# A change to a kernel

A Trainium2 kernel in raw Bass. Each change is traced through the code before it is run; then its result is given, and at the end why.

## The inputs

From the reference program:

~~~python
kernel_name = 'mk_cond_seq_d2_seqx_r2_7add1e'
~~~

The reference program's inputs, by name, type and shape:

~~~text
x: float32 [8, 512, 512]
cond_1024: float32 [8, 512]
L0_cond_w_proj: float32 [1024, 512]
L0_cond_b_proj: float32 [1024]
L0_cond_rms_weight: float32 [512]
L1_cond_w_norm1: float32 [512]
L1_cond_t1_w1: float32 [512, 512]
L1_cond_t1_b1: float32 [512]
L1_cond_t1_w2: float32 [512, 1024]
L1_cond_t1_b2: float32 [1024]
L1_cond_w_norm2: float32 [512]
L1_cond_t2_w1: float32 [512, 512]
L1_cond_t2_b1: float32 [512]
L1_cond_t2_w2: float32 [512, 1024]
L1_cond_t2_b2: float32 [1024]
L1_cond_wq: float32 [512, 512]
L1_cond_bq: float32 [512]
L1_cond_wk: float32 [512, 512]
L1_cond_bk: float32 [512]
L1_cond_wv: float32 [512, 512]
L1_cond_bv: float32 [512]
L1_cond_wo: float32 [512, 512]
L1_cond_bo: float32 [512]
L1_cond_w_gate: float32 [512, 2048]
L1_cond_w_up: float32 [512, 2048]
L1_cond_w_down: float32 [2048, 512]
~~~

## The kernel

This version passes the check below. Parts that the changes do not touch are left out, as marked.

~~~python
from contextlib import ExitStack
import concourse.bass as bass
from concourse import mybir
ALU = mybir.AluOpType
ACT = mybir.ActivationFunctionType
F32 = mybir.dt.float32
F16 = mybir.dt.float16
AX_X = mybir.AxisListType.X
P = 128
B, S, D = 8, 512, 512
H, HD = 16, 32
F = 2048
TT = S // P
KT = D // P
# ... lines 15 to 17 left out
W_SCALE = 256.0
SQRT_D = float(D) ** 0.5
UNSCALE = 1.0 / W_SCALE
# ... lines 21 to 24 left out
VW = 2 * HD + 1
def bank_turns(pre, front, back):
# ... lines 27 to 30 left out
    def if_back(steps):
        return steps if back else []
    steps = qkv(1) + if_back([("wo", t) for t in range(TT)]) + qkv(2) + qkv(3) + if_back([("g", 0), ("u", 0)]) + stack(3)
    steps += if_back([(p, f) for f in range(1, FA) for p in "gu"] + [("dn", 0, 0), ("dn", 0, 1)])
    if pre:
        steps += [("n1", k) for k in range(KT)]
    steps += if_back([("dn", 0, 2), ("dn", 0, 3)] + [(p, f) for f in range(FA, FT) for p in "gu"] + [("dn", 1, 0)])
    if front:
        steps += [("mt",)]
    steps += if_back([("dn", 1, t) for t in range(1, TT)])
    if pre:
        steps += [("qkv", 0, m) for m in "qkv"]
    return {step: n for n, step in enumerate(steps)}
class Body:
    def __init__(self, before=(), it=None, pre=None, front=None, back=None):
        self.pre, self.front, self.back = pre, front, back
        self.turns = bank_turns(*(s is not None for s in (pre, front, back)))
        self.before, self.it = before, it
        self.starting = front is None and pre is not None
        self.filling = back is None and front is not None
# ... lines 51 to 56 left out
        before = sum(Body.count(turns, k) for turns in self.before)
# ... lines 58 to 64 left out
def bodies(engine, program):
# ... lines 66 to 69 left out
    before = [start.turns, first.turns]
    with engine.Fori(0, B - 2) as it:
        loop = Body(before, it, pre=it + 2, front=it + 1, back=it)
        program(loop)
    before = before + [loop.turns] * (B - 2)
    last_front = Body(before, front=B - 1, back=B - 2)
    program(last_front)
    program(Body(before + [last_front.turns], back=B - 1))
class Residual:
    def __init__(self, nc, sb, sem):
        self.nc = nc
        self.xin = sb("xin", [P, TT, D], F32)
# ... lines 82 to 87 stand in the diff
        self.eps_d = sb("eps_d", [P, 2, TT], F32)
        self.x_in, self.rows_in, self.half_set = sem("x_in"), sem("rows_in"), sem("half_set")
        self.sq, self.inv_pre, self.inv_ready = ([sem(f"{s}{i}") for i in range(3)] for s in ("sq", "inv_pre", "inv_ready"))
# ... lines 91 to 96 left out
        nc.gpsimd.memset(self.eps_d[:, 1, :], 1e-5 * D).then_inc(self.half_set, 1)
        pool.wait_ge(self.half_set, 3)
    def load(self, pool, w, scratch, seq, first):
# ... lines 100 to 105 stand in the diff
        for t in range(TT):
            ready(t)
            self.nc.scalar.activation(self.junk, src[:, t, :], ACT.Square, accum_out=self.ssq[:, i, t:t + 1]).then_inc(self.sq[i], 1)
            act.wait_ge(self.sq[i], seq * TT + t + 1)
    def inverse(self, pool, i, seq):
        ssq = self.ssq[:, i, :]
        pool.wait_ge(self.sq[i], seq * TT + TT)
        self.nc.gpsimd.tensor_tensor(ssq, ssq, self.eps_d[:, min(i, 1), :], ALU.add).then_inc(self.inv_pre[i], 1)
        pool.wait_ge(self.inv_pre[i], seq + 1)
        self.nc.gpsimd.tensor_tensor(self.inv[:, i, :], ssq, self.half[:, :], ALU.pow).then_inc(self.inv_ready[i], 1)
    def modulate(self, dve, seq, part):
# ... lines 117 to 121 left out
        for t in range(TT):
            if part == 0:
                self.nc.vector.scalar_tensor_tensor(out=xin[:, t, :], in0=xin[:, t, :], scalar=self.inv[:, 0, t:t + 1], in1=rows[:, 0, :],
                                                    op0=ALU.mult, op1=ALU.mult).then_inc(self.x1a, 1)
            else:
                dve.wait_ge(self.x1a, seq * TT + t + 1)
                self.nc.vector.tensor_tensor(xin[:, t, :], xin[:, t, :], rows[:, 1, :], ALU.add).then_inc(self.x1_ready, 1)
    def save(self, sp, scratch, seq):
        sp.wait_ge(self.x1_ready, seq * TT + TT)
        sp.dma_start(scratch["x1"][seq], self.xin[:, :, :]).then_inc(self.x1_saved, 16)
    def normalise(self, act, i, seq, src):
# ... lines 133 to 135 left out
        for t in range(TT):
            self.nc.scalar.activation(self.xin[:, t, :], src[:, t, :], ACT.Copy, scale=self.inv[:, i, t:t + 1]).then_inc(self.xn_ready[i - 1], 1)
    def first_squares(self, act, seq):
        self.squares(act, 0, seq, self.xin, lambda t: act.wait_ge(self.x_in, seq * 16 + 16))
    def second_squares(self, act, seq):
        self.squares(act, 1, seq, self.xin, lambda t: act.wait_ge(self.x1_ready, seq * TT + t + 1))
def prepare(nc, ctx, w, res, scratch):
    def sb(name, shape, dt=F32):
        return ctx.enter_context(nc.sbuf_tensor(name, shape, dt))
    def sem(name):
        return ctx.enter_context(nc.semaphore(name))
    stage = res["wdn"][:, :, :, :].rearrange("p i f n -> p (i f n)").bitcast(F32).rearrange("p (m k n) -> p m k n", m=4, k=KT)
    cond = sb("p_cond", [B, D])
    cond_t = sb("p_cond_t", [P, KT, B])
    wp = sb("p_wp", [P, 8, 512])
    tern = sb("p_tern", [P, 8, 512], F16)
    tern_t = sb("p_tern_t", [P, KT, 1024], F16)
    pick = sb("p_pick", [P, H], F16)
    absum = sb("p_absum", [P, 1])
    mean = sb("p_mean", [P, 1])
    wscale = sb("p_wscale", [P, 1])
    cmax = sb("p_cmax", [B, 1])
    cinv = sb("p_cinv", [B, 1])
    cfac = sb("p_cfac", [B, 1])
    cint = cond
    cint16 = sb("p_cint16", [B, D], F16)
    cint_t = sb("p_cint_t", [P, KT, B], F16)
    bproj = sb("p_bproj", [B, 1024])
    rmsw = sb("p_rmsw", [B, D])
    emb = sb("p_emb", [B, 1024])
    ones = sb("p_ones", [P, P])
    w1 = sb("p_w1", [P, 2, KT, 512])
    w2 = sb("p_w2", [P, 2, KT, 1024])
    vecs = sb("p_vecs", [P, 2, 4 * KT])
    b1, b2, wn = vecs[:, :, 0:KT], vecs[:, :, KT:3 * KT], vecs[:, :, 3 * KT:4 * KT]
# ... lines 171 to 177 stand in the diff
    ps_e = ctx.enter_context(nc.psum_tensor("p_ps_e", [P, 2, 512], F32))
    ps_s = ctx.enter_context(nc.psum_tensor("p_ps_s", [P, 512], F32))
# ... lines 180 to 182 left out
    small, wp_in, w12_in = sem("p_small"), sem("p_wp_in"), [sem("p_w12_in0"), sem("p_w12_in1")]
    consts_in = sem("p_consts_in")
    v = sem("p_vector_step")
    abs_done, tr_done, tr_free = sem("p_abs_done"), sem("p_tr_done"), sem("p_tr_free")
    sum_done, emb_done, emb_out = sem("p_sum_done"), sem("p_emb_done"), sem("p_emb_out")
# ... lines 188 to 212 stand in the diff
        pool.dma_start(wp[:, :, :], w["w_proj"].rearrange("(r p) c -> p r c", p=P)).then_inc(wp_in, 16)
        pool.dma_start(cond[:, :], w["cond"]).then_inc(small, 16)
        pool.dma_start(bproj[:, :], w["b_proj"].rearrange("(o n) -> o n", o=1).to_broadcast([B, 1024])).then_inc(small, 16)
        pool.dma_start(rmsw[:, :], w["rms_weight"].rearrange("(o n) -> o n", o=1).to_broadcast([B, D])).then_inc(small, 16)
        pool.dma_start(cond_t[:, :, :], w["cond_t"]).then_inc(small, 16)
# ... lines 218 to 255 stand in the diff
        def first_layer(i):
            pe.wait_ge(small, 16 * 5)
            pe.wait_ge(w12_in[i], 32)
            if i:
                pe.wait_ge(y_used, 1)
            for m in range(KT):
                for k in range(KT):
                    mm = nc.tensor.matmul(ps_m[:, m * B:(m + 1) * B], w1[:, i, k, m * P:(m + 1) * P], cond_t[:, k, :],
                                          start=(k == 0), stop=(k == KT - 1))
            mm.then_inc(mlp1, 1)
        def second_layer(i):
            pe.wait_ge(h_ready, i + 1)
            for m in range(8):
                for k in range(KT):
                    mm = nc.tensor.matmul(ps_m[:, 64 + m * B:64 + (m + 1) * B], w2[:, i, k, m * P:(m + 1) * P], z[:, k, :],
# ... lines 271 to 296 stand in the diff
        n_step = [0]
        def then(ins):
            n_step[0] += 1
            ins.then_inc(v, 1)
            dve.wait_ge(v, n_step[0])
        def split_lo(m):
# ... lines 303 to 325 stand in the diff
                                    b1[:, i, :].rearrange("p (k o) -> p k o", o=1).to_broadcast([P, KT, B]), ALU.add).then_inc(z_ready, 1)
        def silu(i):
            dve.wait_ge(sil, i + 1)
            nc.vector.tensor_scalar(ez[:, :, :], ez[:, :, :], 1.0, None, ALU.add).then_inc(mods_ready, 1)
            dve.wait_ge(mods_ready, 2 * i + 1)
            nc.vector.reciprocal(ez[:, :, :], ez[:, :, :]).then_inc(sil_inv, 1)
            dve.wait_ge(sil_inv, i + 1)
            dve.wait_ge(z_ready, i + 1)
            nc.vector.tensor_tensor(z[:, :, :], z[:, :, :], ez[:, :, :], ALU.mult).then_inc(h_ready, 1)
        def modulations(i):
            dve.wait_ge(mlp2, i + 1)
            nc.vector.tensor_tensor(y[:, :, :], ps_m[:, 64:64 + 8 * B].rearrange("p (k b) -> p k b", b=B),
                                    b2[:, i, :].rearrange("p (k o) -> p k o", o=1).to_broadcast([P, 8, B]), ALU.add).then_inc(y_used, 1)
            dve.wait_ge(y_used, 2 * i + 1)
# ... lines 340 to 350 stand in the diff
        nc.vector.tensor_scalar(cinv[:, :], cinv[:, :], 127.0, None, ALU.mult).then_inc(bias_hi, 1)
        dve.wait_ge(bias_hi, 3)
        then(nc.vector.tensor_scalar(cint[:, :], cond[:, :], cinv[:, 0:1], magic, ALU.mult, ALU.add))
        nc.vector.tensor_scalar(cint[:, :], cint[:, :], -magic, -128.0, ALU.add, ALU.max).then_inc(bias_hi, 1)
# ... lines 355 to 367 stand in the diff
                                           in1=bproj[:, c * 512:(c + 1) * 512], op0=ALU.mult, op1=ALU.add).then_inc(v, 1)
        dve.wait_ge(v, 15)
        nc.vector.scalar_tensor_tensor(out=emb[:, 0:D], in0=emb[:, 0:D], scalar=1.0, in1=rmsw[:, :],
# ... lines 371 to 385 stand in the diff
    def sb(name, shape, dt=F32):
        return ctx.enter_context(nc.sbuf_tensor(name, shape, dt))
    def sem(name):
        return ctx.enter_context(nc.semaphore(name))
    wq, wdn, ident16, ident32 = res["wqkvo"], res["wdn"], res["ident16"], res["ident32"]
    rope, kT, v, brow, bones = res["rope"], res["kT"], res["v"], res["brow"], res["bones"]
    bank_free, pair_free, pv_free, stored = res["bank_free"], res["pair_free"], res["pv_free"], res["stored"]
    steps = res["residual"]
# ... lines 394 to 400 stand in the diff
    wgu = sb("wgu", [P, WRING, 2, 2, KT, P], F16)
    acts = sb("acts", [P, 2, 512])
    hf = sb("hf", [P, 2, 512])
    hT = sb("hT", [P, 2, FB, S], F16)
    den = sb("den", [P, TT, H])
    rden = sb("rden", [P, TT, H])
    front = sb("front", [P, 2, 2, TT * S], F16)
# ... lines 408 to 413 left out
    mrow = sb("mrow", [P, S], F16)
# ... lines 415 to 417 left out
    pv = pvb[:, 0:TT * VW].rearrange("p (t c) -> p t c", t=TT)
    hT_flat = hT[:, :, :, :].rearrange("p i f s -> p (i f s)")
    stage = [wgu[:, :, :, :, :, :].rearrange("p s g i k n -> p (s g i k n)").bitcast(F32), hT_flat[:, 0:4096].bitcast(F32)]
    parts_out = [hT_flat[:, 4096:8192].rearrange("p (i n) -> p i n", i=2), nxb[:, :, :, :].rearrange("p i k n -> p i (k n)")]
# ... lines 422 to 429 stand in the diff
            return [wdn[:, i, 4 * c:4 * c + 4, :] for i in range(2)], stage[n % 2].rearrange("p (f n) -> p f n", f=4)
        return [parts_out[n % 2][:, i, :] for i in range(2)], stage[n % 2]
# ... lines 432 to 438 stand in the diff
    x1_in = sem("x1_in")
    nx_ready = [sem("nx_ready0"), sem("nx_ready1")]
# ... lines 441 to 447 left out
    h_hi, h_ready = sem("h_hi"), sem("h_ready")
    PARTS = [(0, 0), (0, 1), (1, 0)]
# ... lines 450 to 456 stand in the diff
            n, c = body.turn("n1", k)
            return bank[n][:, :], bank_filled[n], bank_free[n], c
# ... lines 459 to 462 left out
    def _(sp):
        def program(body):
            n_, f_, b = body.pre, body.front, body.back
            def weights(f):
# ... lines 467 to 469 left out
                sp.wait_ge(bank_filled[n], c)
                sp.dma_start(wgu[:, f % WRING, :, :, :, :], scratch["gu"][(f + WRING) % FT]).then_inc(wgu_in[f % WRING], 16)
            def store(t):
                n, c = body.turn("dn", 1, t)
                sp.wait_ge(bank_free[n], c + 1)
                sp.dma_start(out[b, t * P:(t + 1) * P, :], x2[:, t, :]).then_inc(stored, 16)
            def stage_unit(n):
# ... lines 477 to 482 left out
                sp.dma_start(unit_parts(n)[1], src).then_inc(staged[n % 2], 16)
            def unit_done(n):
                sp.wait_ge(unit_lo, n + 1)
                kind, g, c = units[n]
                if kind == "gu":
                    for i in range(2):
                        dst = scratch["gu"][:, :, g, i, c, :].rearrange("f p n -> p f n")
                        sp.dma_start(dst, unit_parts(n)[0][i].rearrange("p (f n) -> p f n", f=FT)).then_inc(kept[n % 2], 16)
                if n + 2 < len(units):
                    stage_unit(n + 2)
            if b is not None:
                for f in range(FT):
                    if f == FA - 1 and n_ is not None:
                        steps.save(sp, scratch, n_)
# ... lines 497 to 500 left out
            elif body.filling:
                for n in [*UNITS_TOKENS.values(), *UNITS_MAX.values()]:
                    if n == UNITS_MAX[FIRST_NORM[1] + 2]:
                        steps.save(sp, scratch, n_)
                    unit_done(n)
            if f_ is not None:
                n, c = body.turn("mt")
                sp.wait_ge(bank_free[n], c + 1)
                sp.dma_start(qT[96:128, :, :], mrow[96:128, :].rearrange("p (o s) -> p o s", o=1).to_broadcast([32, H, S])).then_inc(mrow_in, 16)
            if b is not None:
                for t in range(TT):
                    store(t)
                if f_ is not None:
                    sp.wait_ge(stored, (b + 1) * 16 * TT + 1)
# ... lines 515 to 521 stand in the diff
                for f in range(WRING):
                    sp.dma_start(wgu[:, f, :, :, :, :], scratch["gu"][f]).then_inc(wgu_in[f], 16)
        bodies(sp, program)
        sp.wait_ge(stored, 16 * TT * B + 1)
    @block.gpsimd
    def _(pool):
        def program(body):
            n_, f_, b = body.pre, body.front, body.back
            if b is not None:
                steps.inverse(pool, 2, b)
                pool.wait_ge(nx_ready[1], b * KT + KT)
            elif f_ is not None:
                pool.wait_ge(nx_ready[0], f_ * KT + KT)
# ... lines 535 to 543 stand in the diff
        bodies(pool, program)
    @block.tensor
    def _(pe):
        def program(body):
# ... lines 548 to 558 left out
            def project(step, lhs, rhs, steps, bias=None, wait=None, only=None):
# ... lines 560 to 562 left out
                if bias is not None:
                    nc.tensor.matmul(bank[n][:, :], bones[:, bias, :], brow[:, :], start=True, stop=False)
                for k in range(steps) if only is None else range(*only):
                    if wait is not None:
                        wait(k)
                    for p, q in PARTS:
                        mm = nc.tensor.matmul(bank[n][:, :], lhs(p, k), rhs(q, k), start=(bias is None and k == 0 and p + q == 0),
                                              stop=(k == steps - 1 and (p, q) == PARTS[-1]))
                if only is None or only[1] == steps:
                    mm.then_inc(bank_filled[n], 1)
            def stack_transposes(t):
                for m, name in enumerate("qk"):
                    pe.wait_ge(rope_ready, f_ * 2 * TT + 2 * t + m + 1)
                    for g in range(2):
# ... lines 577 to 579 left out
                        for h in range(8):
                            mm = nc.tensor.transpose(dst[0:96, h * P:(h + 1) * P], stack[:, m, 8 * g + h, :], ident16[:, :])
# ... lines 582 to 593 left out
            def down_steps(steps):
                for n in steps:
                    down(1, n // FB, only=(n % FB, n % FB + 1))
            def scores_by_queries(h):
                for j in range(2):
                    pe.wait_ge(pair_free[j], f_ * PAIR_TURNS + h + 1)
                    for i in range(2):
                        t = 2 * j + i
                        mm = nc.tensor.matmul(pair[j][:, i, :], qT[0:96, h, t * P:(t + 1) * P], kT[0:96, h, :], start=True, stop=True)
                    mm.then_inc(pair_filled[j], 1)
            def scores_by_keys(h):
                for j in range(2):
                    pe.wait_ge(pair_free[j], f_ * PAIR_TURNS + H + h + 1)
                    for i in range(2):
                        t = 2 * j + i
                        mm = nc.tensor.matmul(pair[j][:, i, :], kT[:, h, t * P:(t + 1) * P], qT[:, h, :], start=True, stop=True)
                    mm.then_inc(pair_filled[j], 1)
            def probs_v(h):
                pe.wait_ge(p_ready, f_ * 2 * H + 2 * h + 2)
                pe.wait_ge(pv_free, f_ * H + h + 1)
                for s in range(TT):
                    for k in range(TT):
                        for a in range(2):
                            mm = nc.tensor.matmul(pvb[:, s * VW:(s + 1) * VW], front[:, h % 2, a, k * S + s * P:k * S + (s + 1) * P],
# ... lines 618 to 668 left out
            if n_ is not None and not body.filling:
                norm_transposes(0, n_)
            if b is not None:
                down(0, 2)
                down(0, 3)
# ... lines 674 to 680 stand in the diff
                        gate_or_up(FA + n // 2, n % 2)
            if b is not None:
                down_steps(range(AROUND))
            if f_ is not None:
# ... lines 685 to 687 left out
                for t in range(TT):
                    mm = nc.tensor.transpose(bank[n][:, :].bitcast(F16)[96:128, t * P:(t + 1) * P],
                                             nm[:, t, :, :].rearrange("p h i -> p (h i)"), ident16[:, :])
# ... lines 691 to 712 left out
    def _(act):
        def program(body):
            n_, f_, b = body.pre, body.front, body.back
            def norm_tiles(i, seq):
                for k in range(KT):
# ... lines 718 to 726 left out
                    modulation = dict(scale=mods[:, i, 0, k:k + 1], bias=mods[:, i, 1, k:k + 1])
                    nc.scalar.activation(acts[:, k % 2, :], ps, ACT.Identity, **modulation)
                    nc.scalar.activation(nx[i][:, 0, k, :], ps, ACT.Identity, **modulation).then_inc(free, 1)
            def gate(f):
# ... lines 731 to 739 left out
                nc.scalar.activation(acts[:, f % 2, :], bank[n][:, :], ACT.Gelu, scale=UNSCALE).then_inc(bank_free[n], 1)
# ... lines 741 to 753 left out
            def take_pv(h):
                act.wait_ge(pv_filled, f_ * H + h + 1)
                nc.scalar.copy(osb[:, :, h, :], pv[:, :, 0:HD])
                nc.scalar.copy(den[:, :, h:h + 1], pv[:, :, 2 * HD:VW]).then_inc(o_copied, 1)
            def qkv(t, seq):
                n, c = body.turn("qkv", t, "v")
                act.wait_ge(bank_filled[n], c)
                nc.scalar.copy(v[:, t, :, 0:HD], bank[n][:, :].rearrange("p (h d) -> p h d", h=H)).then_inc(v_hi, 1)
                if t:
                    q_copy(t - 1)
                for m, name in enumerate("qk"):
# ... lines 765 to 770 left out
                    src = rt[:, m, 0, :].rearrange("p (h o j) -> p h o j", h=H, o=1).to_broadcast([P, H, 2, HD])
# ... lines 772 to 775 left out
            def unit_high(n):
                act.wait_ge(staged[n % 2], 16 * (n // 2 + 1))
                if 2 <= n < N_GU:
                    act.wait_ge(kept[n % 2], 32 * (n // 2))
                (hi, _), src = unit_parts(n)
                nc.scalar.activation(hi, src, ACT.Copy, scale=W_SCALE).then_inc(unit_hi, 1)
            def first_norm():
                act.wait_ge(mods_in[0], n_ * 16 + 16)
# ... lines 784 to 788 left out
            if f_ is not None:
                qkv(1, f_)
                if body.filling:
                    unit_high(UNITS_TOKENS[1])
            if b is not None:
                steps.squares(act, 2, b, x2, wo_added)
                steps.normalise(act, 2, b, x2)
            if f_ is not None:
                qkv(2, f_)
                if body.filling:
                    unit_high(UNITS_TOKENS[2])
            if b is not None:
                act.wait_ge(mods_in[1], b * 16 + 16)
                norm_tiles(1, b)
            if f_ is not None:
                qkv(3, f_)
                if body.filling:
                    unit_high(UNITS_TOKENS[3])
# ... lines 807 to 810 left out
            if b is not None:
                for f in range(1, FA):
                    gate(f)
                    h_high(f - 1)
                    if n_ is not None and f == 2:
                        steps.first_squares(act, n_)
                    if n_ is not None and f == 4:
                        steps.second_squares(act, n_)
                h_high(FA - 1)
                if n_ is not None:
                    steps.normalise(act, 1, n_, xin)
            elif body.filling:
                for h in range(H):
                    if h == FIRST_NORM[0]:
                        steps.first_squares(act, n_)
                    if h in UNITS_MAX:
# ... lines 827 to 835 stand in the diff
                for f in range(FA, FT):
                    gate(f)
# ... lines 838 to 840 left out
            if f_ is not None:
                for h in range(H):
                    for j in range(2):
                        act.wait_ge(pair_filled[j], f_ * PAIR_TURNS + H + h + 1)
                        if j == 1:
                            nc.scalar.activation(front[:, h % 2, 0, 2 * S:4 * S].rearrange("p (k s) -> p k s", k=2), pair[j][:, :, :],
                                                 ACT.Exp, scale=INV_SQRT_HD)
                        if h:
                            act.wait_ge(p_ready, f_ * 2 * H + 2 * h + j - 1)
                        nc.scalar.activation(p32[:, j, :].rearrange("p (k s) -> p k s", k=2), pair[j][:, :, :], ACT.Exp,
                                             scale=INV_SQRT_HD).then_inc(pair_free[j], 1)
                    if h:
                        take_pv(h - 1)
                    if body.filling and h in UNITS_PROBS:
                        unit_high(UNITS_PROBS[h])
# ... lines 856 to 860 left out
    def _(dve):
        def program(body):
            n_, f_, b = body.pre, body.front, body.back
            def norm_split(i, seq):
                for k in range(KT):
                    _, _, free, c = norm_tile(body, i, seq, k)
                    dve.wait_ge(free, c + 1)
                    nc.vector.tensor_tensor(nx[i][:, 1, k, :], acts[:, k % 2, :], nx[i][:, 0, k, :], ALU.subtract).then_inc(nx_ready[i], 1)
            def gate_by_up(f):
# ... lines 870 to 875 left out
                nc.vector.tensor_tensor(hf[:, f % 2, :], bank[n][:, :], acts[:, f % 2, :], ALU.mult).then_inc(bank_free[n], 1)
            def h_low(f):
                dve.wait_ge(h_hi, b * FT + f + 1)
                slot = f - FA if f >= FA else f
                nc.vector.tensor_tensor(hT[:, 1, slot, :], hf[:, f % 2, :], hT[:, 0, slot, :], ALU.subtract).then_inc(h_ready, 1)
            def add(step, t):
                n, c = body.turn(*step)
                dve.wait_ge(bank_filled[n], c)
                nc.vector.scalar_tensor_tensor(out=x2[:, t, :], in0=bank[n][:, :], scalar=UNSCALE * UNSCALE, in1=x2[:, t, :],
                                               op0=ALU.mult, op1=ALU.add).then_inc(bank_free[n], 1)
            def k_copy(t):
                for g in range(2):
                    n, c = body.turn("st", t, "k", g)
                    dve.wait_ge(bank_filled[n], c)
                    nc.vector.tensor_copy(kT[0:96, 8 * g:8 * g + 8, t * P:(t + 1) * P],
                                          bank[n][:, :].bitcast(F16)[0:96, :].rearrange("p (h s) -> p h s", h=8)).then_inc(bank_free[n], 1)
            def rope_tile(t, seq):
                for m, name in enumerate("qk"):
# ... lines 894 to 900 left out
                    nc.vector.tensor_tensor(rt[:, m, 0, :].rearrange("p (h j) -> p h j", h=H), bank[n][:, :].rearrange("p (h j) -> p h j", h=H),
                                            rope[:, t, 0:1, :].to_broadcast([P, H, HD]), ALU.mult)
                    for a in range(2):
                        ins = nc.vector.tensor_tensor(r[:, 1, :, a, :], q[:, :, 1 - a, :],
# ... lines 905 to 907 left out
                    nc.vector.tensor_tensor(rt[:, m, 0, :], rt[:, m, 0, :], rt[:, m, 1, :], ALU.add).then_inc(rope_sum, 1)
                n, c = body.turn("qkv", t, "v")
                dve.wait_ge(v_hi, seq * TT + t + 1)
                nc.vector.tensor_tensor(v[:, t, :, HD:2 * HD], bank[n][:, :].rearrange("p (h d) -> p h d", h=H),
                                        v[:, t, :, 0:HD], ALU.subtract).then_inc(bank_free[n], 1)
                if t:
                    k_copy(t - 1)
                for m in range(2):
                    dve.wait_ge(rope_hi, seq * 2 * TT + 2 * t + m + 1)
                    lo = 2 * HD if m == 0 else HD
                    nc.vector.tensor_tensor(stack[:, m, :, lo:lo + HD], rt[:, m, 0, :].rearrange("p (h j) -> p h j", h=H),
                                            stack[:, m, :, 0:HD], ALU.subtract).then_inc(rope_ready, 1)
            def unit_low(n):
                dve.wait_ge(unit_hi, n + 1)
                (hi, lo), src = unit_parts(n)
                nc.vector.scalar_tensor_tensor(out=lo, in0=src, scalar=W_SCALE, in1=hi, op0=ALU.mult, op1=ALU.subtract).then_inc(unit_lo, 1)
# ... lines 924 to 927 left out
            def negated_maxima():
                for j in range(2):
                    dve.wait_ge(pair_free[j], f_ * PAIR_TURNS + H + 1)
                nc.vector.tensor_scalar(nmf[:, :, :], mx[:, :, :].rearrange("p h t -> p t h"), -1.0, LN_SCALE * float(HD) ** 0.5,
                                        ALU.mult, ALU.add).then_inc(nm_step, 1)
# ... lines 933 to 935 left out
                nc.vector.tensor_tensor(nm[:, :, :, 1], nmf[:, :, :], nm[:, :, :, 0], ALU.subtract).then_inc(nm_ready, 1)
            def split_probs(h):
                for j in range(2):
# ... lines 939 to 941 left out
                    hi = front[:, h % 2, 0, j * 2 * S:(j + 1) * 2 * S]
                    lo = front[:, h % 2, 1, j * 2 * S:(j + 1) * 2 * S]
# ... lines 944 to 946 left out
                    nc.vector.tensor_tensor(lo, p32[:, j, :], hi, ALU.subtract).then_inc(p_ready, 1)
            def add_pv(h):
                dve.wait_ge(o_copied, f_ * H + h + 1)
                nc.vector.tensor_tensor(osb[:, :, h, :], osb[:, :, h, :], pv[:, :, HD:2 * HD], ALU.add).then_inc(pv_free, 1)
            if b is not None:
                for j in range(2):
                    dve.wait_ge(ot_hi, b * 2 + j + 1)
                    nc.vector.tensor_tensor(nxb[:, 1, 2 * j:2 * j + 2, :], pair[j][:, :, :], nxb[:, 0, 2 * j:2 * j + 2, :],
                                            ALU.subtract).then_inc(pair_free[j], 1)
            if f_ is not None:
                rope_tile(1, f_)
                if body.filling:
                    unit_low(UNITS_TOKENS[1])
            if b is not None:
                dve.wait_ge(x1_in, b * 16 + 16)
                for t in range(TT):
                    add(("wo", t), t)
            if f_ is not None:
                rope_tile(2, f_)
                if body.filling:
                    unit_low(UNITS_TOKENS[2])
            if b is not None:
                norm_split(1, b)
            if f_ is not None:
                rope_tile(3, f_)
                if body.filling:
                    unit_low(UNITS_TOKENS[3])
# ... lines 974 to 977 left out
            if b is not None:
                for f in range(1, FA):
                    gate_by_up(f)
                    h_low(f - 1)
                    if n_ is not None and f == 3:
                        steps.modulate(dve, n_, 0)
                        steps.modulate(dve, n_, 1)
                h_low(FA - 1)
                add(("dn", 0, 0), 0)
                add(("dn", 0, 1), 1)
            if n_ is not None and not body.filling:
                norm_split(0, n_)
            if b is not None:
                add(("dn", 0, 2), 2)
                add(("dn", 0, 3), 3)
            for h in range(H + 1):
                if f_ is not None and h < H:
                    head_max(h)
                    if body.filling:
                        if h == FIRST_NORM[0]:
# ... lines 998 to 1004 stand in the diff
                if b is not None:
                    for f in range(FA, FT):
# ... lines 1007 to 1013 left out
                negated_maxima()
            if f_ is not None:
# ... lines 1016 to 1021 stand in the diff
                if f_ is not None and h < H:
                    split_probs(h)
                    if h:
                        add_pv(h - 1)
                    if body.filling and h in UNITS_PROBS:
                        unit_low(UNITS_PROBS[h])
                if b is not None:
                    for t in range(1, TT):
                        if last_head(FB * (t + 1) - 1 - 2 * AROUND, FB * TT - 2 * AROUND, SPREAD) == h - 1:
                            add(("dn", 1, t), t)
            if f_ is not None:
                add_pv(H - 1)
                nc.vector.reciprocal(rden[:, :, :], den[:, :, :]).then_inc(rden_ready, 1)
                dve.wait_ge(rden_ready, f_ + 1)
                dve.wait_ge(pv_free, f_ * H + H + 1)
                for t in range(TT):
                    nc.vector.tensor_tensor(osb[:, t, :, :], osb[:, t, :, :],
                                            rden[:, t, :].rearrange("p (h o) -> p h o", o=1).to_broadcast([P, H, HD]), ALU.mult).then_inc(o_ready, 1)
# ... lines 1040 to 1042 left out
def block_kernel(nc, w, out):
    with ExitStack() as ctx:
        def sb(name, shape, dt):
            return ctx.enter_context(nc.sbuf_tensor(name, shape, dt))
        def sem(name):
            return ctx.enter_context(nc.semaphore(name))
        res = {
            "wqkvo": sb("wqkvo", [P, 4, 2, KT, 512], F16),
            "wdn": sb("wdn", [P, 2, FT, 512], F16),
            "ident16": sb("ident16", [P, P], F16),
            "ident32": sb("ident32", [P, P], F32),
            "rope": sb("rope", [P, TT, 2, HD], F32),
            "kT": sb("kT", [P, H, S], F16),
            "v": sb("v", [P, TT, H, VW], F16),
            "brow": sb("brow", [P, 512], F16),
# ... lines 1058 to 1062 left out
        res["residual"] = Residual(nc, sb, sem)
        res["free"] = [*res["bank_free"], *res["pair_free"], res["pv_free"], res["stored"]]
        scratch = {
            "gu": nc.dram_tensor("gu_split", (FT, P, 2, 2, KT, P), F16).ap(),
            "x1": nc.dram_tensor("x1_saved_dram", (B, P, TT, D), F32).ap(),
            "rows": nc.dram_tensor("rows_all", (B, 1024), F32).ap(),
            "mods": nc.dram_tensor("mods_all", (B, P, 4 * KT), F32).ap(),
        }
        with ExitStack() as inner:
            prepare(nc, inner, w, res, scratch)
        with ExitStack() as inner:
            sequences(nc, inner, w, res, scratch, out)
# ... lines 1075 to 1080 left out
def _constants():
# ... lines 1082 to 1086 left out
    pick = (np.arange(32)[:, None] // 2 == np.arange(16)[None, :]).astype(np.float16)
# ... lines 1088 to 1113 left out
~~~

## The check

Each version is built for the chip and then run in the instruction-level simulator with its race detector on. The run must end, and the outputs must be finite and agree with the reference within bounds. A version can fail by a data race, a semaphore race, a deadlock, NaN or inf, wrong values, a read of memory that it has not written, or a refusal by the build. The simulator fills memory that was never written with NaN and refuses most reads of bytes that still belong to an earlier tile.

## Change 1, to the kernel above

~~~diff
--- before.py
+++ after.py
@@ -82,6 +82,8 @@
         self.p32 = sb("p32", [P, 2, 2 * S], F32)
         self.rows = self.p32[:, 0, :].rearrange("p (c d) -> p c d", c=2)
         self.junk = self.p32[:, 1, 0:D]
+        self.mods = sb("mods", [P, 2, 2, KT], F32)
+        self.mods_in = [sem("mods1_in"), sem("mods2_in")]
         self.ssq = sb("ssq", [P, 3, TT], F32)
         self.inv = sb("inv", [P, 3, TT], F32)
         self.half = sb("half", [P, TT], F32)
@@ -100,6 +102,9 @@
         pool.dma_start(self.xin[:, :, :], w["x"][seq].rearrange("(t p) d -> p t d", p=P)).then_inc(self.x_in, 16)
         if not first:
             self.load_rows(pool, scratch["rows"][bass.ds(seq, 1), :])
+    def load_mods(self, pool, scratch, i, seq):
+        pool.dma_start(self.mods[:, i, :, :].rearrange("p a k -> p (a k)"),
+                       scratch["mods"][seq][:, i * 2 * KT:(i + 1) * 2 * KT]).then_inc(self.mods_in[i], 16)
     def load_rows(self, pool, src):
         pool.dma_start(self.rows.rearrange("p c d -> p (c d)"), src.to_broadcast([P, 2 * D])).then_inc(self.rows_in, 16)
     def squares(self, act, i, seq, src, ready):
@@ -171,7 +176,7 @@
     z = sb("p_z", [P, KT, B])
     ez = sb("p_ez", [P, KT, B])
     y = sb("p_y", [P, 8, B])
-    mods = sb("p_mods", [P, B, 2, 2, KT])
+    mods = sb("p_mods", [P, 2, B, 2, KT])
     bias4 = sb("p_bias4", [4, 512])
     bsplit = sb("p_bsplit", [4, 2, 512], F16)
     ps_t = ctx.enter_context(nc.psum_tensor("p_ps_t", [P, 2, 1024], F16))
@@ -188,25 +193,34 @@
     ones_set, sil_inv = sem("p_ones_set"), sem("p_silu_inv")
     mlp1, mlp2, sil = sem("p_mlp1"), sem("p_mlp2"), sem("p_silu")
     z_ready, h_ready, y_used = sem("p_z_ready"), sem("p_h_ready"), sem("p_y_used")
-    mods_ready, mods_out = sem("p_mods_ready"), sem("p_mods_out")
+    mods_ready, mods_out = sem("p_mods_ready"), [sem("p_mods_out0"), sem("p_mods_out1")]
+    pick_in = sem("p_pick_in")
     bias_in, bias_hi, brow_in = sem("p_bias_in"), sem("p_bias_hi"), sem("p_brow_in")
     rs = res["residual"]
     block = ctx.enter_context(nc.Block())
     @block.sync
     def _(sp):
         sp.dma_start(res["ident16"][:, :], w["ident16"]).then_inc(consts_in, 16)
+        sp.dma_start(pick[96:128, :], w["pick"]).then_inc(pick_in, 16)
+        def layers(i):
+            sp.dma_start(w1[:, i, :, :], w[f"t{i+1}_w1"].rearrange("(k p) n -> p k n", p=P)).then_inc(w12_in[i], 16)
+            sp.dma_start(w2[:, i, :, :], w[f"t{i+1}_w2"].rearrange("(k p) n -> p k n", p=P)).then_inc(w12_in[i], 16)
+        layers(0)
+        layers(1)
         sp.dma_start(res["ident32"][:, :], w["ident32"]).then_inc(consts_in, 16)
         sp.dma_start(res["rope"][:, :, :, :], w["rope"].rearrange("(t p) c j -> p t c j", p=P)).then_inc(consts_in, 16)
-        sp.dma_start(pick[96:128, :], w["pick"]).then_inc(consts_in, 16)
         sp.dma_start(res["bones"][:, :, :], w["bones"]).then_inc(consts_in, 16)
         for m, name in enumerate(["wq", "wk", "wv", "wo"]):
             sp.dma_start(stage[:, m, :, :], w[name].rearrange("(k p) n -> p k n", p=P)).then_inc(staged[m], 16)
-        rs.save(sp, scratch, 0)
-        sp.wait_ge(mods_ready, 4)
-        sp.dma_start(scratch["mods"].rearrange("b p c -> p b c"),
-                     mods[:, :, :, :, :].rearrange("p b s a k -> p b (s a k)")).then_inc(mods_out, 16)
-        sp.wait_ge(mods_out, 16)
+        for i in range(2):
+            if i == 1:
+                rs.save(sp, scratch, 0)
+            sp.wait_ge(mods_ready, 2 * i + 2)
+            sp.dma_start(scratch["mods"][:, :, i * 2 * KT:(i + 1) * 2 * KT].rearrange("b p c -> p b c"),
+                         mods[:, i, :, :, :].rearrange("p b a k -> p b (a k)")).then_inc(mods_out[i], 16)
+        sp.wait_ge(mods_out[1], 16)
         sp.wait_ge(rs.x1_saved, 16)
+        sp.wait_ge(consts_in, 64)
     @block.gpsimd
     def _(pool):
         nc.gpsimd.memset(ones[:, :], 1.0).then_inc(ones_set, 1)
@@ -218,38 +232,42 @@
         pool.dma_start(vecs[:, :, :], w["vecs"]).then_inc(small, 16)
         for m, name in enumerate(["bq", "bk", "bv", "bo"]):
             pool.dma_start(bias4[m:m + 1, :], w[name].rearrange("(o n) -> o n", o=1)).then_inc(bias_in, 16)
-        for i in range(2):
-            pool.dma_start(w1[:, i, :, :], w[f"t{i+1}_w1"].rearrange("(k p) n -> p k n", p=P)).then_inc(w12_in[i], 16)
-            pool.dma_start(w2[:, i, :, :], w[f"t{i+1}_w2"].rearrange("(k p) n -> p k n", p=P)).then_inc(w12_in[i], 16)
         rs.load(pool, w, scratch, 0, first=True)
         rs.constants(pool)
-        pool.wait_ge(v, 4)
+        rs.inverse(pool, 0, 0)
+        pool.wait_ge(v, 13)
         for i in range(2):
             pool.dma_start(res["brow"][4 * i:4 * i + 4, :], bsplit[:, i, :]).then_inc(brow_in, 16)
-        pool.wait_ge(brow_in, 32)
         pool.wait_ge(v, 17)
         pool.dma_start(scratch["rows"], emb[:, :]).then_inc(emb_out, 16)
-        rs.inverse(pool, 0, 0)
         pool.wait_ge(emb_out, 16)
         rs.load_rows(pool, scratch["rows"][0:1, :])
+        pool.wait_ge(mods_out[0], 16)
+        rs.load_mods(pool, scratch, 0, 0)
+        pool.wait_ge(brow_in, 32)
         rs.inverse(pool, 1, 0)
     @block.scalar
     def _(act):
         act.wait_ge(wp_in, 16)
         nc.scalar.activation(tern[:, :, :], wp[:, :, :], ACT.Abs, accum_out=absum[:, :]).then_inc(abs_done, 1)
-        for m in range(4):
+        def exponential(i):
+            act.wait_ge(z_ready, i + 1)
+            nc.scalar.activation(ez[:, :, :], z[:, :, :], ACT.Exp, scale=-1.0).then_inc(sil, 1)
+        def high(m):
             act.wait_ge(staged[m], 16)
             nc.scalar.activation(res["wqkvo"][:, m, 0, :, :], stage[:, m, :, :], ACT.Copy, scale=W_SCALE).then_inc(hi_done, 1)
-        for i in range(2):
-            act.wait_ge(z_ready, i + 1)
-            nc.scalar.activation(ez[:, :, :], z[:, :, :], ACT.Exp, scale=-1.0).then_inc(sil, 1)
-            if i == 0:
-                rs.first_squares(act, 0)
+        exponential(0)
+        rs.first_squares(act, 0)
+        high(0)
+        high(1)
+        exponential(1)
+        high(2)
+        high(3)
         rs.second_squares(act, 0)
         rs.normalise(act, 1, 0, rs.xin)
     @block.tensor
     def _(pe):
-        pe.wait_ge(consts_in, 80)
+        pe.wait_ge(consts_in, 16)
         pe.wait_ge(ones_set, 1)
         pe.wait_ge(abs_done, 1)
         nc.tensor.matmul(ps_s[:, 0:1], ones[:, :], absum[:, :], start=True, stop=True).then_inc(sum_done, 1)
@@ -271,26 +289,26 @@
                                           start=(k == 0), stop=(k == KT - 1))
             mm.then_inc(mlp2, 1)
         first_layer(0)
-        pe.wait_ge(v, 8)
+        second_layer(0)
+        pe.wait_ge(v, 6)
         for k in range(KT):
             if k >= 2:
                 pe.wait_ge(tr_free, k - 1)
             for r in range(8):
                 mm = nc.tensor.transpose(ps_t[:, k % 2, r * P:(r + 1) * P], tern[:, r, k * P:(k + 1) * P], res["ident16"][:, :])
             mm.then_inc(tr_done, 1)
-        pe.wait_ge(v, 12)
+        pe.wait_ge(v, 10)
         pe.wait_ge(tr_free, 3)
         for k in range(KT):
             mm = nc.tensor.transpose(ps_t[:, 0, k * B:(k + 1) * B], cint16[:, k * P:(k + 1) * P], res["ident16"][0:B, 0:B])
         mm.then_inc(tr_done, 1)
+        first_layer(1)
         pe.wait_ge(tr_free, 5)
         for c in range(2):
             for k in range(KT):
                 mm = nc.tensor.matmul(ps_e[0:B, c, :], cint_t[:, k, :], tern_t[:, k, c * 512:(c + 1) * 512],
                                       start=(k == 0), stop=(k == KT - 1))
         mm.then_inc(emb_done, 1)
-        second_layer(0)
-        first_layer(1)
         second_layer(1)
     @block.vector
     def _(dve):
@@ -303,23 +321,6 @@
             dve.wait_ge(hi_done, m + 1)
             nc.vector.scalar_tensor_tensor(out=res["wqkvo"][:, m, 1, :, :], in0=stage[:, m, :, :], scalar=W_SCALE,
                                            in1=res["wqkvo"][:, m, 0, :, :], op0=ALU.mult, op1=ALU.subtract).then_inc(lo_done, 1)
-        nc.vector.memset(res["brow"][:, :], 0.0)
-        then(nc.vector.memset(res["v"][:, :, :, 2 * HD:VW], 1.0))
-        dve.wait_ge(consts_in, 80)
-        then(nc.vector.tensor_copy(res["kT"][96:128, :, :], pick[96:128, :].rearrange("p (h o) -> p h o", o=1).to_broadcast([32, H, S])))
-        dve.wait_ge(bias_in, 16 * 4)
-        then(nc.vector.tensor_scalar(bsplit[:, 0, :], bias4[:, :], W_SCALE, None, ALU.mult))
-        then(nc.vector.scalar_tensor_tensor(out=bsplit[:, 1, :], in0=bias4[:, :], scalar=W_SCALE,
-                                            in1=bsplit[:, 0, :], op0=ALU.mult, op1=ALU.subtract))
-        magic = 12582912.0
-        dve.wait_ge(sum_done, 1)
-        then(nc.vector.tensor_scalar(mean[:, :], ps_s[:, 0:1], 1.0 / (1024 * 512), 1e-5, ALU.mult, ALU.max))
-        then(nc.vector.reciprocal(wscale[:, :], mean[:, :]))
-        then(nc.vector.tensor_scalar(wp[:, :, :], wp[:, :, :], wscale[:, 0:1], magic, ALU.mult, ALU.add))
-        then2 = nc.vector.tensor_scalar(wp[:, :, :], wp[:, :, :], -magic, -1.0, ALU.add, ALU.max)
-        then2.then_inc(bias_hi, 1)
-        dve.wait_ge(bias_hi, 1)
-        then(nc.vector.tensor_scalar(tern[:, :, :], wp[:, :, :], 1.0, None, ALU.min))
         def hidden(i):
             dve.wait_ge(mlp1, i + 1)
             nc.vector.tensor_tensor(z[:, :, :], ps_m[:, 0:KT * B].rearrange("p (k b) -> p k b", b=B),
@@ -340,11 +341,24 @@
             nc.vector.tensor_scalar(y[:, 0:KT, :], y[:, 0:KT, :], 1.0, SQRT_D, ALU.add, ALU.mult).then_inc(y_used, 1)
             dve.wait_ge(y_used, 2 * i + 2)
             wnb = wn[:, i, :].rearrange("p (k o) -> p k o", o=1).to_broadcast([P, KT, B])
-            nc.vector.tensor_tensor(mods[:, :, i, 0, :].rearrange("p b k -> p k b"), y[:, 0:KT, :], wnb, ALU.mult)
-            nc.vector.tensor_copy(mods[:, :, i, 1, :].rearrange("p b k -> p k b"), y[:, KT:8, :]).then_inc(mods_ready, 1)
+            nc.vector.tensor_tensor(mods[:, i, :, 0, :].rearrange("p b k -> p k b"), y[:, 0:KT, :], wnb, ALU.mult)
+            nc.vector.tensor_copy(mods[:, i, :, 1, :].rearrange("p b k -> p k b"), y[:, KT:8, :]).then_inc(mods_ready, 1)
+        nc.vector.memset(res["brow"][:, :], 0.0)
+        then(nc.vector.memset(res["v"][:, :, :, 2 * HD:VW], 1.0))
+        dve.wait_ge(pick_in, 16)
+        then(nc.vector.tensor_copy(res["kT"][96:128, :, :], pick[96:128, :].rearrange("p (h o) -> p h o", o=1).to_broadcast([32, H, S])))
+        magic = 12582912.0
+        dve.wait_ge(sum_done, 1)
+        then(nc.vector.tensor_scalar(mean[:, :], ps_s[:, 0:1], 1.0 / (1024 * 512), 1e-5, ALU.mult, ALU.max))
+        then(nc.vector.reciprocal(wscale[:, :], mean[:, :]))
+        then(nc.vector.tensor_scalar(wp[:, :, :], wp[:, :, :], wscale[:, 0:1], magic, ALU.mult, ALU.add))
         dve.wait_ge(small, 16 * 5)
+        hidden(0)
+        nc.vector.tensor_scalar(wp[:, :, :], wp[:, :, :], -magic, -1.0, ALU.add, ALU.max).then_inc(bias_hi, 1)
+        silu(0)
+        dve.wait_ge(bias_hi, 1)
+        then(nc.vector.tensor_scalar(tern[:, :, :], wp[:, :, :], 1.0, None, ALU.min))
         then(nc.vector.tensor_reduce(cmax[:, :], cond[:, :], AX_X, ALU.max, apply_absolute_value=True))
-        hidden(0)
         nc.vector.tensor_scalar(cmax[:, :], cmax[:, :], 1e-5, None, ALU.max).then_inc(bias_hi, 1)
         dve.wait_ge(bias_hi, 2)
         then(nc.vector.reciprocal(cinv[:, :], cmax[:, :]))
@@ -355,13 +369,18 @@
         dve.wait_ge(bias_hi, 4)
         then(nc.vector.tensor_scalar(cint16[:, :], cint[:, :], 127.0, None, ALU.min))
         then(nc.vector.tensor_scalar(cfac[:, :], cmax[:, :], 1.0 / 127.0, mean[0:B, 0:1], ALU.mult, ALU.mult))
+        modulations(0)
         for k in range(KT):
             dve.wait_ge(tr_done, k + 1)
             nc.vector.tensor_copy(tern_t[:, k, :], ps_t[:, k % 2, :]).then_inc(tr_free, 1)
         dve.wait_ge(tr_done, 5)
         nc.vector.tensor_copy(cint_t[:, :, :], ps_t[:, 0, 0:KT * B].rearrange("p (k b) -> p k b", b=B)).then_inc(tr_free, 1)
-        silu(0)
-        split_lo(0)
+        hidden(1)
+        silu(1)
+        dve.wait_ge(bias_in, 16 * 4)
+        then(nc.vector.tensor_scalar(bsplit[:, 0, :], bias4[:, :], W_SCALE, None, ALU.mult))
+        then(nc.vector.scalar_tensor_tensor(out=bsplit[:, 1, :], in0=bias4[:, :], scalar=W_SCALE,
+                                            in1=bsplit[:, 0, :], op0=ALU.mult, op1=ALU.subtract))
         dve.wait_ge(emb_done, 1)
         for c in range(2):
             nc.vector.scalar_tensor_tensor(out=emb[:, c * 512:(c + 1) * 512], in0=ps_e[0:B, c, :], scalar=cfac[:, 0:1],
@@ -371,15 +390,13 @@
                                        op0=ALU.add, op1=ALU.mult).then_inc(v, 1)
         dve.wait_ge(v, 16)
         nc.vector.tensor_scalar(emb[:, 0:D], emb[:, 0:D], SQRT_D, None, ALU.mult).then_inc(v, 1)
+        split_lo(0)
         split_lo(1)
-        modulations(0)
-        split_lo(2)
-        hidden(1)
-        silu(1)
+        modulations(1)
         rs.modulate(dve, 0, 0)
         rs.modulate(dve, 0, 1)
+        split_lo(2)
         split_lo(3)
-        modulations(1)
         for s in res["free"]:
             dve.sem_inc(s, 1)
 def sequences(nc, ctx, w, res, scratch, out):
@@ -394,7 +411,7 @@
     xin, p32, inv_ready, x1_ready, xn_ready = steps.xin, steps.p32, steps.inv_ready, steps.x1_ready, steps.xn_ready
     osb = xin[:, :, :].rearrange("p t (h d) -> p t h d", h=H)
     x2 = sb("x2", [P, TT, D])
-    mods = sb("mods", [P, 2, 2, KT])
+    mods = steps.mods
     nxa = sb("nxa", [P, 2, KT, S], F16)
     nxb = sb("nxb", [P, 2, KT, S], F16)
     qT = sb("qT", [P, H, S], F16)
@@ -422,8 +439,9 @@
     units = [("gu", g, k) for g in range(2) for k in range(KT)] + [("dn", 0, c) for c in range(FT // 4)]
     N_GU = 2 * KT
     UNITS_TOKENS = {t: t - 1 for t in range(1, TT)}
-    UNITS_MAX = {1 + 3 * i: TT - 1 + i for i in range(5)}
-    UNITS_PROBS = {1 + 3 * i: TT + 4 + i for i in range(4)}
+    UNITS_MAX = {1 + 3 * i: TT - 1 + i for i in range(4)}
+    UNITS_BETWEEN = [TT + 3, TT + 4]
+    UNITS_PROBS = {1 + 4 * i: TT + 5 + i for i in range(3)}
     def unit_parts(n):
         kind, _, c = units[n]
         if kind == "dn":
@@ -432,7 +450,7 @@
     bank_filled = [sem(f"bank{k}_filled") for k in range(RING)]
     pair_filled = [sem(f"pair{j}_filled") for j in range(2)]
     pv_filled = sem("pv_filled")
-    mods_in = [sem("mods1_in"), sem("mods2_in")]
+    mods_in = steps.mods_in
     wgu_in = [sem(f"wgu_in{i}") for i in range(WRING)]
     staged, kept = ([sem(f"{s}{i}") for i in range(2)] for s in ("staged", "kept"))
     unit_hi, unit_lo = sem("unit_hi"), sem("unit_lo")
@@ -450,7 +468,7 @@
     INV_SQRT_HD = 1.0 / float(HD) ** 0.5
     nx = [nxa, nxb]
     AROUND = FB // 2
-    FIRST_NORM = (2, 5, 12)
+    FIRST_NORM = (2, 5, 8, 12)
     SPREAD = H
     def norm_tile(body, i, seq, k):
         if i == 0:
@@ -515,7 +533,7 @@
             if f_ is not None:
                 sp.dma_start(x2[:, :, :], scratch["x1"][f_]).then_inc(x1_in, 16)
             if body.filling:
-                for n in UNITS_PROBS.values():
+                for n in [*UNITS_BETWEEN, *UNITS_PROBS.values()]:
                     unit_done(n)
                 for j in range(2):
                     sp.wait_ge(kept[j], 16 * N_GU)
@@ -535,9 +553,8 @@
             if n_ is not None and not body.starting:
                 steps.load(pool, w, scratch, n_, first=False)
             for i, seq in enumerate((n_, f_)):
-                if seq is not None:
-                    pool.dma_start(mods[:, i, :, :].rearrange("p a k -> p (a k)"),
-                                   scratch["mods"][seq][:, i * 2 * KT:(i + 1) * 2 * KT]).then_inc(mods_in[i], 16)
+                if seq is not None and not body.starting:
+                    steps.load_mods(pool, scratch, i, seq)
             if n_ is not None and not body.starting:
                 steps.inverse(pool, 0, n_)
                 steps.inverse(pool, 1, n_)
@@ -674,7 +691,7 @@
             for h in range(H):
                 if f_ is not None:
                     scores_by_queries(h)
-                    if body.filling and h == FIRST_NORM[2]:
+                    if body.filling and h == FIRST_NORM[3]:
                         norm_transposes(0, n_)
                 if b is not None:
                     for n in shared(2 * FB, h):
@@ -827,9 +844,12 @@
                         unit_high(UNITS_MAX[h])
                     if h == FIRST_NORM[1]:
                         steps.second_squares(act, n_)
+                    if h == FIRST_NORM[2]:
                         steps.normalise(act, 1, n_, xin)
-                    if h == FIRST_NORM[2]:
+                    if h == FIRST_NORM[3]:
                         first_norm()
+                for n in UNITS_BETWEEN:
+                    unit_high(n)
             if n_ is not None and not body.filling:
                 first_norm()
             if b is not None:
@@ -998,7 +1018,7 @@
                             steps.modulate(dve, n_, 0)
                         if h == FIRST_NORM[1]:
                             steps.modulate(dve, n_, 1)
-                        if h == FIRST_NORM[2]:
+                        if h == FIRST_NORM[3]:
                             norm_split(0, n_)
                         if h in UNITS_MAX:
                             unit_low(UNITS_MAX[h])
@@ -1016,6 +1036,9 @@
                 n, c = body.turn("mt")
                 dve.wait_ge(bank_filled[n], c)
                 nc.vector.tensor_copy(mrow[96:128, :], bank[n][:, :].bitcast(F16)[96:128, 0:S]).then_inc(bank_free[n], 1)
+            if body.filling:
+                for n in UNITS_BETWEEN:
+                    unit_low(n)
             if b is not None:
                 add(("dn", 1, 0), 0)
             for h in range(H + 1):
~~~

### Trace

**Step 1, the hunks in order.**
- Residual gains SBUF `mods` [P,2,2,KT] (64 bytes per partition), `mods_in` and `load_mods`.
- `p_mods` is reordered to [P,2,B,2,KT], with the same size.
- `mods_out` becomes two semaphores and `pick_in` is new.
- Sync: ident16 goes first, pick on `pick_in`, w1/w2 move here from gpsimd, ident32/rope/bones come later, mods are stored in two halves, and `consts_in` is waited to 64 at the end.
- Gpsimd: `inverse(0)` moves earlier, the `v` wait becomes 13, and `load_mods` 0 is issued here.
- Scalar: `exponential` and `high` are interleaved.
- Tensor: `consts_in` is waited to 16, and the two MLP layers move.
- Vector: `then` calls, MLP parts and `split_lo` are reordered.
- Sequences: `mods` and `mods_in` are aliases, the unit tables change, FIRST_NORM has four entries, and `load_mods` is skipped in the starting body.

**Step 2, the step count of `v`.** In the new order: v memset 1, kT 2, mean 3, wscale 4, wp 5, tern 6, cmax 7, cinv 8, cint 9, cint16 10, cfac 11, bsplit 12 and 13. The two emb halves give 14 and 15, then `wait_ge(v, 15)`, 16, `wait_ge(v, 16)`, 17. PE waits 6 for tern and 10 for cint16. Pool waits 13 for bsplit and 17 for emb. All match. `bias_hi` still runs 1 (wp), 2 (cmax), 3 (cinv), 4 (cint), as waited.

**Step 3, is DVE's in-place work on wp and tern safe?** `sum_done` follows `abs_done`, so ACT has left both buffers. The wp write at `v` 5 is waited before `-magic`, and `bias_hi` 1 is waited before tern reads wp.

**Step 4, does the MLP chain circle?** PE `first_layer(0)` needs `small` 80 and `w12_in[0]` 32. `hidden(0)` raises `z_ready`, ACT `exponential(0)` raises `sil`, and `silu(0)` raises `h_ready`. `second_layer(0)` raises `mlp2`. PE then needs `v` 6, which DVE reaches before `modulations(0)`. DVE copies the transposes after that, so `tr_free` 3 arrives. `first_layer(1)` needs `y_used` 1, raised earlier in `modulations(0)`. `hidden(1)` follows `mlp1` 2, and `second_layer(1)` waits for `h_ready` 2. No circle appears.

`mods_ready` counts silu(0) 1, modulations(0) 2, silu(1) 3, modulations(1) 4. The in-silu waits 1 and 3 and the sync waits 2 and 4 agree.

**Step 5, ps_m and z reuse.** `first_layer(1)` writes columns 0:32 only after `y_used` 1, hence after `hidden(0)` and after the read of columns 64:128. `hidden(1)` rewrites z after `mlp2` 1 was waited, so PE has finished reading it. While DVE reads ps_m in `hidden(1)`, PE works in ps_e and then halts on `h_ready` 2. These close by waits.

**Step 6, the constants semaphore.** The increments of `consts_in` are:
- `sp.dma_start(res["ident16"]...).then_inc(consts_in, 16)`
- the same for ident32, rope and bones, a total of 64.

The sync queue has no wait among them; pick and four weight loads stand between ident16 and ident32, on other semaphores. The old PE wait was 80, the full total of five transfers. The new one is `pe.wait_ge(consts_in, 16)`, a partial total. Must those 16 come from ident16? The Trainium skill's DMA page says that completion is not FIFO per issuing engine: a transfer's increments come engine by engine, and two transfers in flight on one semaphore can fill each other's count. Ident16 may stand at 10 while ident32 gives 6, and the wait passes.

**Step 7, can another PE wait rescue it?** The first use of ident16 is the tern transpose. Before it PE waits on `ones_set`, `abs_done`, `small`, `w12_in[0]`, `h_ready` and `v` 6. None of these counts ident16's completion. `w12_in[0]` belongs to w1/w2, issued after ident16, but their completion does not prove that of ident16. `pick_in` is likewise separate. The sync wait for 64 comes at the block's end and does not precede PE's. So `consts_in` 16 is PE's only wait on ident16's own semaphore, and different increments can meet it. The suspicion follows through to a fault.

**Step 8, the other split semaphores.** Sync waits `mods_out[1]` to 16 and Pool waits `mods_out[0]` to 16, one transfer each. `pick_in` has one transfer and a wait of 16. `w12_in[i]` is waited to 32, its total; `brow_in` also to 32. These are full counts.

**Step 9, load_mods.** Pool issues it after `mods_out[0]`, so the DRAM columns 0:8 have been written. The tile belongs to Residual and outlives prepare. The starting body's ACT waits `mods_in[0]` to `n_ * 16 + 16` = 16. The next body's Pool waits `nx_ready[0]` to KT before reloading i=0 with seq 1, and loads i=1 with seq 0. The starting skip leaves out only i=0, since its front is None.

**Step 10, Residual on prepare.** Pool's `inverse(0)` needs `sq[0]` 4 from ACT after `exponential(0)`; that does not depend on Pool's later bsplit DMA. `modulate` on DVE precedes `second_squares` and `inverse(1)`. Pool reaches rows after `v` 17, which DVE raises before `modulate`. `rs.save` on sync waits `x1_ready` 4 between the mods stores; `modulations(1)` on DVE does not need it.

**Step 11, units.** FT = 16, so there are 12 units. TOKENS hold 0..2, MAX 3..6 at heads 1, 4, 7, 10, BETWEEN 7 and 8, and PROBS 9..11 at heads 1, 5, 9. `UNITS_MAX[FIRST_NORM[1] + 2]` is `UNITS_MAX[7]` = 5, present. Units 7 and 8 are staged by `unit_done(5)` and `unit_done(6)`. Sync handles mt before them; DVE copies mrow before `unit_low(7)`, so no cycle. The kept total is 4 units of 32, or 128, equal to `16 * N_GU`. Normalise at head 8 comes after the save, which follows `unit_done(4)`. The lines with its own waits are left out.

**Step 12, weighing.** Space grows by 64 bytes, and the new DMA operands are SBUF or DRAM. The counts and MLP dependencies close. The remaining fault is the partial wait on a semaphore shared by four unordered transfers. It is present on every schedule as an ambiguous wait, although the simulated timing may well deliver ident16 early. The forecast is a semaphore race report at PE's `consts_in` 16. The reservation is that a detector treating one queue as in order would let it pass.

Verdict before the run: it fails with a semaphore race (chance of passing: 24 in 100).

### Result

The version failed with a semaphore race.

~~~text
SemaphoreRace: SP (I-58) increments semaphore 136:p_consts_in from 16 to 32 and is not ordered after PE (I-160)'s wait for it >= 16, which can be met by SP (I-52) (incremented it to 16) and also by this update: on hardware the wait may pass after either.
~~~

## Trying a fix

Steps 6 and 7 found this: PE (I-160) waits for 16 on p_consts_in, likely met by ident16 (SP I-52), while SP (I-58), likely ident32, raises it to 32. Ident16 needs its own semaphore; the final SP wait then counts three transfers, 48.

~~~diff
--- before.py
+++ after.py
@@ -195,5 +195,5 @@
     z_ready, h_ready, y_used = sem("p_z_ready"), sem("p_h_ready"), sem("p_y_used")
     mods_ready, mods_out = sem("p_mods_ready"), [sem("p_mods_out0"), sem("p_mods_out1")]
-    pick_in = sem("p_pick_in")
+    pick_in, ident_in = sem("p_pick_in"), sem("p_ident_in")
     bias_in, bias_hi, brow_in = sem("p_bias_in"), sem("p_bias_hi"), sem("p_brow_in")
     rs = res["residual"]
@@ -201,5 +201,5 @@
     @block.sync
     def _(sp):
-        sp.dma_start(res["ident16"][:, :], w["ident16"]).then_inc(consts_in, 16)
+        sp.dma_start(res["ident16"][:, :], w["ident16"]).then_inc(ident_in, 16)
         sp.dma_start(pick[96:128, :], w["pick"]).then_inc(pick_in, 16)
         def layers(i):
@@ -221,5 +221,5 @@
         sp.wait_ge(mods_out[1], 16)
         sp.wait_ge(rs.x1_saved, 16)
-        sp.wait_ge(consts_in, 64)
+        sp.wait_ge(consts_in, 48)
     @block.gpsimd
     def _(pool):
@@ -268,5 +268,5 @@
     @block.tensor
     def _(pe):
-        pe.wait_ge(consts_in, 16)
+        pe.wait_ge(ident_in, 16)
         pe.wait_ge(ones_set, 1)
         pe.wait_ge(abs_done, 1)
~~~

One transfer now raises `ident_in`, so the PE wait for 16 is its full count. The wait of SP for 48 is the full count of ident32, rope and bones, and a stale 64 would have hung. The patch costs one more semaphore inside `prepare`. The remaining risk is a fault that the first report hid, in the reordered vector work, the `mods` halves or the moved units; the printed counts of these close, so a pass is likelier. Chance of passing: 85 in 100.

The patched version passed the check.

The run confirms that ident16 on `ident_in`, waited to 16, and a closing SP wait of 48 end the report, and that no second fault shows on the simulated run; the patched version was not run on a chip. This cures the fault and keeps the change's early PE start, at the price of one semaphore. A PE wait for 64 would also do, but would make PE wait for ident32, rope and bones.

## Why change 1 failed

A wait on a semaphore shared by transfers in flight with no wait among them proves one of them complete only when it asks for the total of all. The rule is that of the Trainium skill's DMA page, where completion is not FIFO per issuing engine. On a chip the PE wait for 16 could therefore pass while `ident16` is partly unwritten. A wrong transpose is not shown, however: PE first waits `w12_in[0]` to 32, and those 128-partition loads follow ident16 on the same queue over all 16 engines, where each semaphore increment lands only after that engine's earlier writes. The checker does not count that as an order between the increments that can meet the wait on `consts_in`, and it is this wait that it reports. Before the change, the full-total wait of 80 protected the same load.

The trace in hindsight. The forecast was right. Step 6 decided it and holds. Step 7 holds for the semaphore wait that the checker judges, but it goes too far in saying that the completion of w1 and w2 does not prove that of ident16: with their increments strongly ordered on all 16 engines, a chip would have landed ident16 by then. Step 11 takes FT = 16 from left-out lines, though F = 2048 and P = 128 suggest it, and it leaves the waits of `normalise` open. The result settles step 12's doubt whether the detector treats one queue as ordered: it does not for the increments of these transfers on one semaphore. The patched version's pass supports the closed counts and dependencies of the other steps, in the simulator only.

To carry over. When a wait on a semaphore shared by several DMAs in flight is lowered from the full total to a part of it, check whether a later transfer's increments can meet it. A transfer that must be waited for alone needs its own semaphore, even when it is issued first on the same queue, unless the later transfers on that semaphore are issued only after the wait or after its full count has been waited for.
